# A change to a kernel

A Trainium2 kernel in Tile. Each change is traced through the code before it is run; then its result is given, and at the end why.

## The inputs

From the reference program:

~~~python
kernel_name = 'mk_gnn_resnorm_d1_gnn_128_55a191'
def setup_inputs(seed: int = 0):
    np.random.seed(seed)
    _w = jnp.asarray
    def _rec_inputs():
        import jax
        import jax.numpy as jnp
        _gk = jax.random.key(seed)
        x = -1.785e-05 + 0.08841 * jax.random.normal(jax.random.fold_in(_gk, 1), (50000, 128), jnp.float32)
        _s = jax.random.randint(jax.random.fold_in(_gk, 2), (400000,), 0, 50000, jnp.int32)
        _d = jax.random.randint(jax.random.fold_in(_gk, 3), (400000,), 0, 50000, jnp.int32)
        _loop = jnp.arange(50000, dtype=jnp.int32)
        src = jnp.concatenate([_s, _d, _loop])
        dst = jnp.concatenate([_d, _s, _loop])
        _o = jnp.argsort(dst, stable=True)
        src = src[_o]
        dst = dst[_o]
        edge_type_16 = jax.random.randint(jax.random.fold_in(_gk, 12), (850000,), 0, 16, jnp.int32)
        return x, src, dst, edge_type_16
    x, src, dst, edge_type_16 = _rec_inputs()
    def _L0_gnn_setup():
        import jax, jax.numpy as jnp
        import numpy as np
        N_ENT = 50000
        N_REL = 16
        N_BASES = 8
        H_DIM = 128
        N_EDGES = 800000
        def _rgcn_layer(h, src, dst, rel, basis, w_comp, loop_w, bias):
            W = jnp.einsum('rb,bio->rio', w_comp, basis)
            seg = dst.astype(jnp.int32) * N_REL + rel.astype(jnp.int32)
            agg = jax.ops.segment_sum(h[src], seg, num_segments=N_ENT * N_REL)
            agg = agg.reshape(N_ENT, N_REL, -1)
            msg = jnp.einsum('nri,rio->no', agg, W)
            out = msg + h @ loop_w + bias
            return jax.nn.relu(out)
        key = jax.random.key(seed)
        ks = jax.random.split(key, 12)
        s = 1.0 / np.sqrt(H_DIM)
        inp = {'entity_emb': jax.random.normal(ks[0], (N_ENT, H_DIM), jnp.float32) * s, 'basis1': jax.random.normal(ks[1], (N_BASES, H_DIM, H_DIM), jnp.float32) * s, 'w_comp1': jax.random.normal(ks[2], (N_REL, N_BASES), jnp.float32) * (1.0 / np.sqrt(N_BASES)), 'loop_w1': jax.random.normal(ks[3], (H_DIM, H_DIM), jnp.float32) * s, 'bias1': jnp.zeros((H_DIM,), jnp.float32), 'basis2': jax.random.normal(ks[4], (N_BASES, H_DIM, H_DIM), jnp.float32) * s, 'w_comp2': jax.random.normal(ks[5], (N_REL, N_BASES), jnp.float32) * (1.0 / np.sqrt(N_BASES)), 'loop_w2': jax.random.normal(ks[6], (H_DIM, H_DIM), jnp.float32) * s, 'bias2': jnp.zeros((H_DIM,), jnp.float32), 'src': jax.random.randint(ks[7], (N_EDGES,), 0, N_ENT, jnp.int32), 'dst': jax.random.randint(ks[8], (N_EDGES,), 0, N_ENT, jnp.int32), 'rel_type': jax.random.randint(ks[9], (N_EDGES,), 0, N_REL, jnp.int32)}
        return inp
    _L0_gnn_all = _L0_gnn_setup()
    _L0_gnn_in = {k: v for k, v in _L0_gnn_all.items() if k in ('basis1', 'w_comp1', 'loop_w1', 'bias1', 'basis2', 'w_comp2', 'loop_w2', 'bias2', )}
    del _L0_gnn_all
    return {
        "x": x,
        "src": src,
        "dst": dst,
        "edge_type_16": edge_type_16,
        "L0_gnn_basis1": _L0_gnn_in["basis1"],
        "L0_gnn_w_comp1": _L0_gnn_in["w_comp1"],
        "L0_gnn_loop_w1": _L0_gnn_in["loop_w1"],
        "L0_gnn_bias1": _L0_gnn_in["bias1"],
        "L0_gnn_basis2": _L0_gnn_in["basis2"],
        "L0_gnn_w_comp2": _L0_gnn_in["w_comp2"],
        "L0_gnn_loop_w2": _L0_gnn_in["loop_w2"],
        "L0_gnn_bias2": _L0_gnn_in["bias2"],
    }
~~~

## The kernel

This version passes the check below. Parts that the changes do not touch are left out, as marked.

~~~python
from contextlib import ExitStack
import concourse.bass as bass
import concourse.tile as tile
from concourse import mybir
from concourse._compat import with_exitstack
from concourse.bass import ds
F32 = mybir.dt.float32
I32 = mybir.dt.int32
BF16 = mybir.dt.bfloat16
U8 = mybir.dt.uint8
U16 = mybir.dt.uint16
AF = mybir.ActivationFunctionType
OP = mybir.AluOpType
AX = mybir.AxisListType
PSUM = bass.MemoryType.PSUM
DRAM = bass.MemoryType.DRAM
P = 128
EPR = 850000
ROW = 10
WN = 12
K = P // WN
S = K * WN
RUN = 672
HALF = K // 2
LIVE = HALF * P
BITS = 6
LK = 64
LBITS = 10
FETCH = 2
AT = 8
PER = 5
Q = AT // 2
BANK = 512
WEIGHTS = AT * PER * 8
BITS_AT_ONCE = BANK - WEIGHTS
RING = 6
J = 4
NEAR = 128
BATCH = 4
LAG = BATCH + 2
EPS = 1e-5
def divisor(n, most):
    return max(d for d in range(1, most + 1) if n % d == 0)
@with_exitstack
def tile_rgcn_resnorm(
    ctx: ExitStack,
    tc: tile.TileContext,
    x: bass.AP,
    edges: bass.AP,
    row_last: bass.AP,
    basis1: bass.AP,
    w_comp1: bass.AP,
    loop_w1: bass.AP,
    bias1: bass.AP,
    basis2: bass.AP,
    w_comp2: bass.AP,
    loop_w2: bass.AP,
    bias2: bass.AP,
    out: bass.AP,
):
    nc = tc.nc
    N, D = x.shape
    NR, NB = w_comp1.shape
    E = edges.shape[1] // 3
    R, M = -(-E // RUN), E - N
    C = -(-M // (K * P))
    NG = -(-R // P)
    GN, NGR = J * P, -(-N // (J * P))
    T = P // NR // 2
    ROWS = list(range(0, 2 * C, P)) if 2 * C <= P else [0, *range(P - 8, 2 * C, P)]
    NP = NG * P * LIVE
    def needed(j):
        end = min(2 * C, ROWS[j + 1] if j + 1 < len(ROWS) else 2 * C) * LIVE
        return min(NG - 1, -(-(end + LIVE) * E // (M * RUN * P)) - 1) if j else 0
    assert D == P and N >= P and edges.shape[0] == 1 and AT * NR == P and PER * NB * WN <= BANK and 2 * K * NB + NB * NR + NR + 1 <= WEIGHTS and WN <= NR and K <= T * J and PER == HALF and S <= P and C >= 4 and M > 0 and N % C == 0 and N % J == 0 and J * D == BANK and C % BATCH == 1 and C > 4 * BATCH and RUN - LK // 2 == LIVE and 2 * C <= NG * P and N <= 1 << 16 and E % ROW == 0
    full, rest = divmod(N, P)
    U = divisor(full, 15)
    assert E < 1 << 24 and 2 * N < 1 << 24
    dram = ctx.enter_context(tc.tile_pool(name="dram", bufs=1, space=DRAM))
    H1 = dram.tile([N, D], F32, name="H1")
    FULL = dram.tile([2 * NP, 2], F32, name="FULL")
    NL = -(-(N + LK) // GN) * GN
    LREL = dram.tile([2 * NL, 1], I32, name="LREL")
    consts = ctx.enter_context(tc.tile_pool(name="consts", bufs=1))
    ps_c = ctx.enter_context(tc.tile_pool(name="ps_c", bufs=1, space=PSUM))
    col = consts.tile([P, P], F32, name="col")
    nc.gpsimd.iota(col, pattern=[[1, P]], base=0, channel_multiplier=0, allow_small_or_imprecise_dtypes=True)
    part = consts.tile([P, 1], F32, name="part")
    nc.gpsimd.iota(part, pattern=[[0, 1]], base=0, channel_multiplier=1, allow_small_or_imprecise_dtypes=True)
    ident = consts.tile([P, P], F32, name="ident")
    nc.vector.tensor_scalar(ident, col, part, None, op0=OP.is_equal)
    fixed = ps_c.tile([P, BANK], F32, name="fixed")
    table = fixed[:, 2 * K * NB : 2 * K * NB + NB * NR].rearrange("p (b r) -> p b r", b=NB)
    of_rel = fixed[:, WEIGHTS - NR - 1 : WEIGHTS]
    nc.vector.tensor_copy(of_rel, col[:, : NR + 1])
    grid = of_rel[:, :WN]
    eps = consts.tile([P, 1], F32, name="eps")
    nc.vector.memset(eps, EPS)
    COMP, BASIS, LOOP, BIAS = [], [], [], []
    def weighed():
        for n, (basis, w_comp, loop_w, bias) in enumerate(
            ((basis1, w_comp1, loop_w1, bias1), (basis2, w_comp2, loop_w2, bias2))
        ):
            bs = consts.tile([P, NB, D], F32, name=f"basis{n}")
            nc.scalar.dma_start(bs, basis.rearrange("b i o -> i b o"))
            BASIS.append(bs)
            wc = consts.tile([P, NR, NB], F32, name=f"comp{n}")
            nc.scalar.dma_start(
                wc, bass.AP(tensor=w_comp.tensor, offset=w_comp.offset, ap=[[0, P], [NB, NR], [1, NB]])
            )
            COMP.append(wc)
            lw = consts.tile([P, D], F32, name=f"loop{n}")
            nc.scalar.dma_start(lw, loop_w)
            LOOP.append(lw)
            b = consts.tile([P, D], F32, name=f"bias{n}")
            nc.scalar.dma_start(b, bass.AP(tensor=bias.tensor, offset=bias.offset, ap=[[0, P], [1, D]]))
            BIAS.append(b)
    ps_a = ctx.enter_context(tc.tile_pool(name="ps_a", bufs=2, space=PSUM))
    ps_o = ctx.enter_context(tc.tile_pool(name="ps_o", bufs=3, space=PSUM))
    ps_n = ctx.enter_context(tc.tile_pool(name="ps_n", bufs=2, space=PSUM))
    def gather(to, of, idx):
        return nc.gpsimd.indirect_dma_start(
            out=to, out_offset=None, in_=of, in_offset=bass.IndirectOffsetOnAxis(ap=idx, axis=0)
        )
    def turned(h, m, sb):
        tp = ps_o.tile([P, BANK], F32, name="po")
        nc.tensor.transpose(tp[:, :m], h, ident[:m, :m])
        hT = sb.tile([P, P], F32, name="hT")
        nc.scalar.copy(hT[:, :m], tp[:, :m])
        return hT[:, :m]
    def column(j, first, ap):
        return bass.AP(tensor=edges.tensor, offset=edges.offset + j * E + first, ap=ap)
    rows = [consts.tile([P, D], F32, name=f"g{i}") for i in range(RING * PER)]
    src = consts.tile([P, 2 * C * HALF], I32, name="src")
    key = consts.tile([P, 2 * C * HALF], U8, name="key")
    rel = consts.tile([P, 2 * C * HALF], U8, name="rel")
    node4 = consts.tile([P, C], F32, name="node4")
    which = consts.tile([P, C, J], U8, name="which")
    col4 = consts.tile([P, P], F32, name="col4")
    nc.gpsimd.iota(col4, pattern=[[J, P]], base=0, channel_multiplier=0, allow_small_or_imprecise_dtypes=True)
    first_of = consts.tile([1, C], F32, name="first_of")
    apart_by = consts.tile([P, 1], F32, name="apart_by")
    bad = consts.tile([1, 1], I32, name="bad")
    squares = consts.tile([P, NG], F32, name="squares")
    odd = consts.tile([P, 1], F32, name="odd")
    picked = consts.tile([P, 5 * NG + len(ROWS) + 2], F32, name="picked")
    ones = consts.tile([P, P], F32, name="ones")
    place = consts.tile([P, RUN], F32, name="place")
    bit = fixed[:, WEIGHTS:].bitcast(I32)
    spread = [consts.tile([HALF, S], F32, name=f"spread{h}") for h in range(2)]
    within = consts.tile([P, 1], F32, name="within")
    odd_i = consts.tile([P, 1], I32, name="odd_i")
    nc.gpsimd.iota(odd_i, pattern=[[0, 1]], base=0, channel_multiplier=1)
    nc.vector.tensor_scalar(odd_i, odd_i, 1, None, op0=OP.bitwise_and)
    nc.vector.tensor_copy(odd, odd_i)
    nc.vector.tensor_scalar(apart_by, odd, float(NP), None, op0=OP.mult)
# ... lines 157 to 160 left out
    def set_up(pool):
        for h in range(2):
# ... lines 163 to 169 left out
            ahead = pool.tile([HALF, S], F32, name="ahead")
            nc.vector.tensor_scalar(ahead, spread[h], 0.0, None, op0=OP.is_ge)
            nc.vector.scalar_tensor_tensor(spread[h], spread[h], float(WN), ahead, op0=OP.is_lt, op1=OP.mult)
        later = pool.tile([HALF, 1], F32, name="later")
        nc.vector.tensor_scalar(later, part[:HALF], float(HALF), None, op0=OP.add)
        po = ps_o.tile([P, BANK], F32, name="po")
        nc.tensor.matmul(po[:S, :1], spread[0], part[:HALF], start=True, stop=False)
        nc.tensor.matmul(po[:S, :1], spread[1], later, start=False, stop=True)
        nc.vector.scalar_tensor_tensor(within[:S], po[:S, :1], float(-WN), part[:S], op0=OP.mult, op1=OP.add)
        yield
        none = pool.tile([P, NL // P], I32, name="none")
# ... lines 181 to 183 left out
        yield
    def read(j, to, first, step, length):
        whole = max(0, min(P, (E - length - first) // step + 1))
        at = j * E + first
        if whole:
            nc.sync.dma_start(
                to[:whole], bass.AP(tensor=edges.tensor, offset=edges.offset + at, ap=[[step, whole], [1, length]])
            )
        for row in range(whole, P):
            left = min(E - first - row * step, length)
            if left > 0:
                nc.sync.dma_start(
                    to[row : row + 1, :left],
                    bass.AP(tensor=edges.tensor, offset=edges.offset + at + row * step, ap=[[left, 1], [1, left]]),
                )
    def closed_up(word, low, last, bits, wanted=None):
        for b in range(bits):
            step = 1 << b
            end = last - step
            if wanted is not None:
                end = min(end, wanted + (1 << bits) - (2 << b))
            for a in range(0, end, BITS_AT_ONCE):
                k = min(BITS_AT_ONCE, end - a)
                nc.vector.tensor_scalar(
                    bit[:, :k], word[:, a + step : a + step + k], 1 << low + b, None, op0=OP.bitwise_and
                )
                moved = nc.vector.copy_predicated(word[:, a : a + k], bit[:, :k], word[:, a + step : a + step + k])
            yield moved
    def runs(g, pool, asked):
        r0 = g * P
        m = min(P, R - r0)
        word = pool.tile([P, RUN], I32, name="word")
        d_i = pool.tile([P, RUN + 1], I32, name="d_i")
        r_i = pool.tile([P, RUN], I32, name="r_i")
        ends = r0 * RUN + P * RUN + 1 > E
        if ends:
            nc.vector.memset(word, 0)
            nc.vector.memset(d_i, N)
            nc.vector.memset(r_i, 0)
        read(1, d_i, r0 * RUN, RUN, RUN + 1)
        read(0, word, r0 * RUN, RUN, RUN)
        read(2, r_i, r0 * RUN, RUN, RUN)
        s_i = pool.tile([P, RUN], I32, name="s_i")
# ... lines 227 to 229 left out
        if g:
            yield
        halves = word.bitcast(U16).rearrange("p (e h) -> p e h", h=2)
        quarters = word.bitcast(U8).rearrange("p (e q) -> p e q", q=4)
        first = pool.tile([P, 1], F32, name="run_first")
        nc.vector.tensor_copy(first, d_i[:, 0:1])
        k_f = pool.tile([P, RUN], F32, name="k_f")
        nc.vector.tensor_scalar(k_f, d_i[:, :RUN], first, None, op0=OP.subtract)
        filled = nc.scalar.copy(quarters[:, :, 3], r_i)
        loop = pool.tile([P, RUN], F32, name="loop_f")
        nc.vector.tensor_tensor(loop, d_i[:, 1:], d_i[:, :RUN], op=OP.subtract)
        nc.vector.scalar_tensor_tensor(quarters[:, :, 2], loop, 0.0, k_f, op0=OP.is_equal, op1=OP.mult)
        loops = pool.tile([P, 1], F32, name="loops")
        nc.vector.tensor_tensor(loops, d_i[:, RUN:], d_i[:, 0:1], op=OP.subtract)
        taken = pool.tile([P, 1], F32, name="taken")
        if ends:
            nc.vector.tensor_scalar(taken, part, float(m - 1), float(RUN), op0=OP.is_lt, op1=OP.mult)
            some = pool.tile([P, 1], F32, name="some")
            nc.vector.tensor_scalar(
                some, part, float(m - 1), float(min(RUN, E - (r0 + m - 1) * RUN)), op0=OP.is_equal, op1=OP.mult
            )
            nc.vector.tensor_add(taken, taken, some)
            nc.vector.tensor_tensor(taken, taken, loops, op=OP.subtract)
        else:
            nc.vector.tensor_scalar(taken, loops, -1.0, float(RUN), op0=OP.mult, op1=OP.add)
        to = pool.tile([P, 1], F32, name="to")
        nc.vector.scalar_tensor_tensor(to, part, float(RUN), first, op0=OP.mult, op1=OP.subtract)
        nc.vector.tensor_scalar(to, to, float(r0 * RUN), 0.0, op0=OP.add, op1=OP.max)
        to_i = pool.tile([P, 1], I32, name="to_i")
        nc.vector.scalar_tensor_tensor(to_i, to, float(NP - LIVE), apart_by, op0=OP.min, op1=OP.add)
        full = pool.tile([P, LIVE, 2], F32, name="full")
        nc.vector.memset(full, 0.0)
        for h in range(2):
            nc.sync.dma_start(
                FULL[h * NP + r0 * LIVE : h * NP + (r0 + P) * LIVE].rearrange("(p e) w -> p e w", e=LIVE), full
            )
        yield filled
        yield from closed_up(word, 16, RUN, BITS)
        real = pool.tile([P, LIVE], F32, name="real")
        nc.vector.tensor_scalar(real, place[:, :LIVE], taken, None, op0=OP.is_lt)
        nc.vector.tensor_tensor(full[:, :, 0], halves[:, :LIVE, 0], real, op=OP.mult)
        both = pool.tile([P, LIVE], F32, name="both")
        nc.vector.scalar_tensor_tensor(
            both, quarters[:, :LIVE, 3], float(1 << 16), quarters[:, :LIVE, 2], op0=OP.mult, op1=OP.add
        )
        nc.vector.scalar_tensor_tensor(full[:, :, 1], both, first, real, op0=OP.add, op1=OP.mult)
        yield
        nc.gpsimd.indirect_dma_start(
            out=FULL,
            out_offset=bass.IndirectOffsetOnAxis(ap=to_i[:m], axis=0),
            in_=full[:m].rearrange("p e w -> p (e w)"),
            in_offset=None,
        )
        yield
        yield from loops_of(g, pool, m, d_i, k_f, r_i, loop, loops, asked)
        nc.vector.scalar_tensor_tensor(
            k_f, loop, 1.0, loop, op0=OP.mult, op1=OP.mult, accum_out=squares[:, g : g + 1]
        )
        yield
        itself = s_i.bitcast(F32)
# ... lines 290 to 298 left out
        nc.vector.tensor_scalar(
            picked[:, 5 * g + 2 : 5 * g + 3], loops, float((1 << BITS) - 1), None, op0=OP.is_le
        )
        before = [ROWS[j + 1] for j in range(len(ROWS) - 1) if needed(j) < g]
        nc.vector.tensor_scalar(
            picked[0:1, 5 * g + 3 : 5 * g + 4],
            d_i[0:1, 0:1],
            float(r0 * RUN - max(before, default=0) * LIVE),
            None,
            op0=OP.is_le,
        )
        yield
    def loops_of(g, pool, m, d_i, k_f, r_i, loop, loops, asked):
        word = pool.tile([P, RUN], I32, name="l_word")
        halves = word.bitcast(U16).rearrange("p (e h) -> p e h", h=2)
        nc.scalar.activation(halves[:, :, 0], r_i, AF.Identity, bias=1.0)
        nc.vector.tensor_tensor(k_f, place, k_f, op=OP.subtract)
        yield
        nc.vector.tensor_tensor(halves[:, :, 1], k_f, loop, op=OP.mult)
        yield
        yield from closed_up(word, 16, RUN, LBITS, LK)
        rel = pool.tile([P, LK], I32, name="l_rel")
        nc.vector.scalar_tensor_tensor(
            rel, col[:, :LK], loops, halves[:, :LK, 0], op0=OP.is_lt, op1=OP.mult
        )
        to = pool.tile([P, 1], I32, name="l_to")
        nc.vector.scalar_tensor_tensor(to, odd, float(NL), d_i[:, 0:1], op0=OP.mult, op1=OP.add)
        yield
        nc.vector.tensor_scalar(picked[0:1, 5 * g + 4 : 5 * g + 5], d_i[0:1, 0:1], float(asked()), None, op0=OP.is_ge)
        nc.gpsimd.indirect_dma_start(
            out=LREL,
            out_offset=bass.IndirectOffsetOnAxis(ap=to[:m], axis=0),
            in_=rel[:m],
            in_offset=None,
        )
        yield
    def rows_of(j, pool):
        r0 = ROWS[j]
        m = (ROWS[j + 1] if j + 1 < len(ROWS) else 2 * C) - r0
        parts = [pool.tile([P, LIVE, 2], F32, name=name) for name in ("full", "parts")]
        for h in range(2):
# ... lines 340 to 345 left out
        srcf = pool.tile([P, LIVE], F32, name="both")
        nc.vector.tensor_tensor(srcf[:m], parts[0][:m, :, 0], parts[1][:m, :, 0], op=OP.add)
        node = pool.tile([P, RUN], I32, name="word")[:, :LIVE]
        nc.vector.tensor_tensor(node[:m], parts[0][:m, :, 1], parts[1][:m, :, 1], op=OP.add)
        halves = node.bitcast(U16).rearrange("p (e h) -> p e h", h=2)
        yield
        def put(of, to):
            at = to[:, r0 * HALF : (r0 + m) * HALF].rearrange("e (r k) -> e k r", k=HALF)
            for k0 in range(0, HALF, BANK // P):
                n = min(BANK // P, HALF - k0)
                tp = ps_a.tile([P, BANK], F32, name="pa")
                for k in range(n):
# ... lines 358 to 360 left out
                t = tp[:, : n * P].rearrange("e (k r) -> e k r", r=P)[:, :, :m]
                if to is src:
                    placed = nc.vector.tensor_scalar(at[:, k0 : k0 + n, :], t, float(N - 1), None, op0=OP.min)
                else:
                    placed = nc.scalar.copy(at[:, k0 : k0 + n, :], t)
            return placed
        placed = put(srcf, src)
        begin = pool.tile([P, HALF], F32, name="begin")
        tiles = halves[:m, :, 0].rearrange("p (k e) -> p k e", e=P)
        nc.vector.tensor_copy(begin[:m], tiles[:, :, 0])
        keyf = pool.tile([P, RUN], I32, name="l_word").bitcast(F32)[:, :LIVE]
# ... lines 372 to 377 left out
        if (r0 + m) * LIVE > M:
            last = pool.tile([P, 1], F32, name="last")
            nc.vector.tensor_scalar(
                last, part, -float(LIVE), float(M - 1 - r0 * LIVE), op0=OP.mult, op1=OP.add
            )
            beyond = pool.tile([P, LIVE], F32, name="real")
            nc.vector.tensor_scalar(
                beyond[:m], place[:m, :LIVE], last[:m], 64.0, op0=OP.is_gt, op1=OP.mult
            )
            nc.vector.tensor_tensor(keyf[:m], beyond[:m], keyf[:m], op=OP.max)
        relf = pool.tile([P, LIVE], F32, name="relf")
        nc.scalar.copy(relf[:m], halves[:m, :, 1])
        yield placed
        put(keyf, key)
        put(relf, rel)
        yield
        po = ps_o.tile([P, BANK], F32, name="po")
        nc.tensor.transpose(po[:HALF, :m], begin[:m], ident[:m, :m])
        offs = pool.tile([HALF, P], F32, name="offs")
        nc.scalar.copy(offs[:, :m], po[:HALF, :m])
        c0, cs = r0 // 2, m // 2
        half = offs[:, :m].rearrange("k (c h) -> k c h", h=2)
        nc.vector.tensor_copy(first_of[:, c0 : c0 + cs], half[0:1, :, 0])
        yield
        po = ps_o.tile([P, BANK], F32, name="po")
        for h in range(2):
            nc.tensor.matmul(po[:S, :cs], spread[h], half[:, :, h], start=h == 0, stop=h == 1)
        at_i = pool.tile([P, P // 2], I32, name="at_i")
        nc.vector.tensor_scalar(at_i[:S, :cs], po[:S, :cs], within[:S], None, op0=OP.add)
        j_i = pool.tile([P, P // 2], I32, name="j_i")
        nc.vector.tensor_scalar(j_i[:S, :cs], at_i[:S, :cs], J - 1, None, op0=OP.bitwise_and)
        yield
        nc.vector.tensor_tensor(node4[:S, c0 : c0 + cs], at_i[:S, :cs], j_i[:S, :cs], op=OP.subtract)
# ... lines 411 to 427 left out
    def count_up(pool):
        last = 5 * NG + len(ROWS)
        off = pool.tile([1, C], F32, name="off_all")
        even = pool.tile([1, C], F32, name="even")
# ... lines 432 to 439 left out
        for i, (most, op) in enumerate(((-NEAR, OP.is_ge), (NEAR, OP.is_le))):
# ... lines 441 to 449 left out
        pick = pool.tile([P, 2], F32, name="pick")
        nc.vector.tensor_reduce(pick[:, 0:1], squares, AX.X, OP.add)
        nc.vector.tensor_reduce(pick[:, 1:2], picked, AX.X, OP.add)
        total = ps_o.tile([P, BANK], F32, name="po")
        nc.tensor.matmul(total[:1, :2], ones[:, 0:1], pick, start=True, stop=True)
        off = pool.tile([1, 2], F32, name="off2")
# ... lines 456 to 460 left out
    def normed(t, k, m, to, sb):
        st = sb.tile([P, k, 6], F32, name="st")
        mv = sb.tile([P, k, 2], F32, name="mv")
        for j in range(k):
            nc.vector.bn_stats(st[:m, j, :], t[:, j, :])
            nc.vector.bn_aggr(mv[:m, j, :], st[:m, j, :])
        sd = sb.tile([P, k], F32, name="sd")
        nc.scalar.activation(sd[:m], mv[:m, :, 1], AF.Sqrt, bias=eps[:m])
        yield
        rs = sb.tile([P, k], F32, name="rs")
        nc.vector.reciprocal(rs[:m], sd[:m])
        nm = sb.tile([P, k], F32, name="nm")
        nc.vector.scalar_tensor_tensor(nm[:m], mv[:m, :, 0], -1.0, rs[:m], op0=OP.mult, op1=OP.mult)
        yield
        for j in range(k):
            nc.scalar.activation(to[:, j, :], t[:, j, :], AF.Identity, bias=nm[:m, j : j + 1], scale=rs[:m, j : j + 1])
    def chunked():
        with (
            tc.tile_pool(name="pr", bufs=1) as pr,
            tc.tile_pool(name="hp", bufs=2) as hp,
            tc.tile_pool(name="sb", bufs=3) as sb,
        ):
            def ks(c):
                return min(K, -(-M // P) - c * K)
            ALONE = C - BATCH - 1
            def nodes(g):
                return min(GN, N - g * GN) // J
            def first(g):
                return max(0, -(-(g * GN - NEAR) // (N // C)) - 1)
            def final(g):
                return min(C - 1, ((g + 1) * GN - 1 + NEAR) // (N // C))
            def of_group(of, g):
                return of[g * GN : g * GN + nodes(g) * J, :].rearrange("(p j) d -> p j d", j=J)
            def summed_over(kinds, k):
                terms = hp.tile([P, T * J, NB, NR], F32, name="terms", bufs=1)[:, :k]
                nc.vector.tensor_tensor(
                    terms,
                    kinds[:, :, None, :].to_broadcast([P, k, NB, NR]),
                    table[:, None, :, :].to_broadcast([P, k, NB, NR]),
                    op=OP.mult,
                )
                return terms
            def weights(c):
                k = ks(c) + (ks(c + 1) if c + 1 < C else 0)
                kinds = hp.tile([P, 2 * K, NR], BF16, name="kinds", bufs=1)[:, :k]
                nc.vector.tensor_tensor(
                    kinds,
                    of_rel[:, None, :NR].to_broadcast([P, k, NR]),
                    rel[:, c * K : c * K + k, None].to_broadcast([P, k, NR]),
                    op=OP.is_equal,
                )
                for at in range(0, k, K):
                    k1 = min(K, k - at)
                    terms = summed_over(kinds[:, at : at + k1], k1)
                    pm = fixed[:, at * NB : (at + K) * NB].rearrange("p (k b) -> p k b", b=NB)
                    nc.vector.tensor_reduce(pm[:, :k1], terms, AX.X, OP.add)
                    weighed_for[c + at // K] = pm
                    yield
            def loop_weights(g, n):
                few = min(T, NGR - g)
                which_rel = hp.tile([P, 2, T, J], I32, name="lrel", bufs=1)
# ... lines 522 to 531 left out
                both = hp.tile([P, 2, T * J, NR], BF16, name="both_kinds", bufs=1)
# ... lines 533 to 544 left out
                lw = hp.tile([P, T * J, NB], F32, name="lw")
                nc.vector.tensor_reduce(lw[:, : few * J], terms, AX.X, OP.add)
                yield lw.rearrange("p (t j) b -> p j t b", t=T)
            def from_itself(g, of, n):
                m = nodes(g)
                h = sb.tile([P, J, D], F32, name="h_own", bufs=1)
# ... lines 551 to 559 left out
                po = ps_o.tile([P, BANK], F32, name="po")
# ... lines 561 to 564 left out
                hT = sb.tile([P, J, P], F32, name="hT", bufs=2)
                nc.scalar.copy(hT[:, :, :m], po.rearrange("p (j e) -> p j e", j=J)[:, :, :m])
                hTs[g] = hT
                yield
                ls = sb.tile([P, J, D], F32, name="ls")
                lss[g] = ls
                few = BANK // D
                if g == 0:
                    nc.vector.tensor_copy(by[:, NB, :], BIAS[n])
                for j in range(J):
                    for b in range(0, NB, few):
                        hb = ps_o.tile([P, BANK], F32, name="po")
# ... lines 577 to 589 left out
                        if b + few < NB:
                            yield
                    nc.vector.tensor_reduce(ls[:m, j, :], by[:m].rearrange("p b d -> p d b"), AX.X, OP.add)
                    yield
            def slots(c, k, aT, n):
                for _ in range(NB):
                    yield
                ps = ps_o.tile([P, BANK], F32, name="po")
                for b in range(NB):
                    nc.tensor.matmul(
                        ps[: k * WN, :D], aT[:, b, : k * WN], BASIS[n][:, b, :], start=b == 0, stop=b == NB - 1
                    )
                yield spread_out(c, ps[:, :D])
            def spread_out(c, of):
                k = ks(c) * WN
                st = sb.tile([P, J, D], F32, name="slots", bufs=BATCH)
                nc.vector.tensor_tensor(
                    st[:k],
                    of[:k, None, :].to_broadcast([k, J, D]),
                    which[:k, c, :, None].to_broadcast([k, J, D]),
                    op=OP.mult,
                )
                return st
            def slots_of_batch(c, aT, st, n):
                for _ in range(2):
                    yield
                ps = ps_o.tile([P, BANK], F32, name="po")
# ... lines 617 to 620 left out
                by_slot = sb.tile([P, BATCH * S], F32, name="by_slot", bufs=1)
                nc.scalar.copy(by_slot, ps[:, : BATCH * S])
                for _ in range(NB - 2):
                    yield
                po = ps_o.tile([P, BANK], F32, name="po")
# ... lines 626 to 634 left out
            def masks_of(c):
                k, masks = ks(c) * WN, []
                for g in range(NGR):
                    if first(g) <= c <= final(g):
                        own = sb.tile([P, P], F32, name=f"own{g % 2}", bufs=2)
                        nc.vector.tensor_scalar(
                            own[:k], col4[:k], node4[:k, c : c + 1], float(-g * GN), op0=OP.subtract, op1=OP.is_equal
                        )
                        masks.append((g, own[:k]))
                return masks
            def to_nodes(c, n):
                k, ended = ks(c) * WN, []
                of = st.pop(c)
                for g, own in masks.pop(c):
                    m = nodes(g)
                    if c == first(g):
                        sums[g] = ps_n.tile([P, BANK], F32, name="pn")
                        if n:
                            xw = xws[g] = sb.tile([P, J, D], F32, name="xw", bufs=2)
                            nc.sync.dma_start(xw[:m], of_group(x, g))
                    nc.tensor.matmul(
                        sums[g],
                        own,
                        of[:k].rearrange("s j d -> s (j d)"),
# ... lines 659 to 661 left out
                    if c == first(g):
                        hT = hTs.pop(g)
                        for j in range(J):
                            nc.tensor.matmul(
                                sums[g][:m, j * D : (j + 1) * D], hT[:, j, :m], LOOP[n], start=False, stop=False
                            )
                    if c == final(g):
                        ended.append(g)
                return ended
            def finish(g, n):
                m = nodes(g)
                ls = lss.pop(g)[:m]
                nc.vector.tensor_tensor(ls, sums.pop(g)[:m].rearrange("p (j d) -> p j d", j=J), ls, op=OP.add)
                if n == 0:
                    yield
                    nc.scalar.activation(ls, ls, AF.Relu)
                    nc.sync.dma_start(of_group(H1, g), ls)
                else:
                    nc.vector.scalar_tensor_tensor(ls, ls, 0.0, xws.pop(g)[:m], op0=OP.max, op1=OP.add)
                    yield
                    yield from normed(ls, J, m, ls, sb)
                    nc.sync.dma_start(of_group(out, g), ls)
                yield
            def done(steps):
                for _ in steps:
                    pass
            loaded, stored = [0], [1]
            rest_of_set_up = set_up(pr)
            next(rest_of_set_up)
            first_runs = runs(0, pr, lambda: 0)
            filled = next(first_runs)
            for _ in range(BITS + 2):
                next(first_runs)
            first_rows = rows_of(0, pr)
            next(first_rows)
            placed = next(first_rows)
            beginning = ExitStack()
            beginning.enter_context(tc.issue_after(placed.ins))
            with tc.issue_after(filled.ins):
                weighed()
            done(rest_of_set_up)
            done(first_rows)
            ready = [0]
            def later_rows():
                g = 0
                for j in range(1, len(ROWS)):
                    while g < needed(j):
                        g += 1
                        yield from runs(g, pr, lambda: loaded[0])
                        stored[0] = g + 1
                    yield from rows_of(j, pr)
                    ready[0] = j
                while g < NG - 1:
                    g += 1
                    yield from runs(g, pr, lambda: loaded[0])
                    stored[0] = g + 1
            coming = later_rows()
            ordered = ExitStack()
            ordered.enter_context(tc.manual_schedule(engines={mybir.EngineType.PE, mybir.EngineType.Pool, mybir.EngineType.DVE, mybir.EngineType.Activation}))
            for n, of in enumerate((x, H1)):
                weighed_for = {}
                aTs, st, hots, masks, sums, lss, xws, hTs, lws, ending = {}, {}, {}, {}, {}, {}, {}, {}, [], []
                by = hp.tile([P, NB + 1, D], F32, name="by", bufs=1)
                def hot_of(c):
                    pm = weighed_for.pop(c)
                    own = hp.tile([P, K, WN], BF16, name="own")
                    nc.vector.tensor_tensor(
                        own[:, : ks(c)],
                        grid[:, None, :].to_broadcast([P, ks(c), WN]),
                        key[:, c * K : c * K + ks(c), None].to_broadcast([P, ks(c), WN]),
                        op=OP.is_equal,
                    )
                    hot = hp.tile([P, K, NB, WN], F32, name="hot", bufs=3)
                    nc.vector.tensor_tensor(
                        hot[:, : ks(c)],
                        pm[:, : ks(c), :, None].to_broadcast([P, ks(c), NB, WN]),
                        own[:, : ks(c), None, :].to_broadcast([P, ks(c), NB, WN]),
                        op=OP.mult,
                    )
                    return hot
                def sum_up(c):
                    at = c % BATCH * S
                    for st[c] in slots(c, ks(c), aTs[c // BATCH][:, :, at : at + S], n):
                        yield
                def added_in(c):
                    if c < ALONE + 2:
                        return [c - LAG] if c >= LAG else []
                    at = ALONE - BATCH + 2 * (c - ALONE - 2)
                    return [at, at + 1] if c < C else list(range(at, C))
                def own_of_all():
                    for g in range(NGR):
                        while now[0] < min(first(g) + LAG - 5, C - LAG - 2):
                            yield
                        if n == 0 and g % T == 0:
                            end = min(N, (g + T) * GN)
                            while stored[0] < min(NG, -(-(end + NEAR) * E // (N * RUN * P))):
                                next(coming)
                            loaded[0] = end
                        yield from from_itself(g, of, n)
                        made[0] = g + 1
                def add(c):
                    for g in to_nodes(c, n):
                        assert made[0] > g
                        ending.append(finish(g, n))
                def beside(t, c, owning, summing, weighing):
                    if t == 2:
                        next(weighing, None)
                    if t in (0, 5, 7):
                        next(owning, None)
                    if c < ALONE + 2:
                        if t in (1, 3, 6, 9):
                            next(summing, None)
                    elif 1 <= t <= 4:
                        for _ in range(NB // 4):
                            next(summing, None)
                        if t == 4:
                            done(summing)
                            if c == C - 1:
                                done(sum_up(c - 1))
                    if t in (2, 6, 9) and ending:
                        if next(ending[0], 0) == 0:
                            ending.pop(0)
                    if t == 8:
                        for one in added_in(c):
                            add(one)
                tiles = -(-M // P)
                def row_of(t):
                    turn, k = divmod(n * tiles + t, RING * PER)
                    return rows[k if turn % 2 == 0 else k // PER * PER + PER - 1 - k % PER]
                def fetch(some):
                    for t in some:
                        if t < tiles:
                            gather(row_of(t), of, src[:, t : t + 1])
                now, made = [0], [0]
                owning = own_of_all()
                for c in range(C):
                    now[0] = c
                    if n == 0 and c:
                        next(coming, None)
                        while ready[0] + 1 < len(ROWS) and 2 * min(C, c + FETCH + 5) > ROWS[ready[0] + 1]:
                            next(coming)
                    if c == 0:
                        fetch(range(RING * PER))
                        nc.vector.tensor_copy(table, COMP[n].rearrange("p r b -> p b r"))
                        weighing = weights(0)
                        done(weighing)
                        hots[0] = hot_of(0)
                        hots[1] = hot_of(1)
                        if n == 0:
                            done(first_runs)
                    if c % 2 == 0 and c + 2 < C:
                        weighing = weights(c + 2)
                    hot = hots.pop(c)
                    if c % BATCH == 0:
                        aTs[c // BATCH] = hp.tile([P, NB, BATCH * S], F32, name="aT")
                    aT, place_of = aTs[c // BATCH], c % BATCH * S
                    if c >= ALONE + 2:
                        if c == ALONE + 2:
                            done(summing)
                        summing = sum_up(c - 2)
                    elif c % BATCH == 0:
                        summing = slots_of_batch(c - BATCH, aTs[c // BATCH - 1], st, n) if c else iter(())
                    for k in range(0, K, PER):
                        m = min(PER, ks(c) - k)
                        if m > 0:
                            pa = ps_a.tile([P, BANK], F32, name="pa")
                        for i in range(PER):
# ... lines 829 to 833 left out
                                    start=True,
                                    stop=True,
                                )
                            if i == m - 1:
                                at = c * K + k + RING * PER
                                fetch(range(at, at + PER))
                                nc.scalar.copy(
                                    aT[:, :, place_of + k * WN : place_of + (k + m) * WN].rearrange(
                                        "d b (i w) -> d i b w", w=WN
                                    ),
                                    pa[:, : m * NB * WN].rearrange("d (i b w) -> d i b w", i=m, w=WN),
                                )
                            beside(k + i, c, owning, summing, weighing)
                    if c + 2 < C:
                        hots[c + 2] = hot_of(c + 2)
                    for one in added_in(c + 1) if c + 1 < C else ():
                        masks[one] = masks_of(one)
                    if n == 0 and c == 3:
                        beginning.close()
                    if n == 0 and c == C - 1:
                        done(coming)
                        count_up(pr)
                done(owning)
                for one in added_in(C):
                    masks[one] = masks_of(one)
                    if one == C - 1:
                        done(sum_up(one))
                    add(one)
                for each in ending:
                    done(each)
            ordered.close()
    def summed():
        L1 = dram.tile([N, D], F32, name="L1")
        L2 = dram.tile([N, D], F32, name="L2")
        with tc.tile_pool(name="io", bufs=2) as io, tc.tile_pool(name="sbf", bufs=2) as sb:
            before = io.tile([P, P], F32, name="before", bufs=1)
            nc.vector.tensor_scalar(before, col, part, None, op0=OP.is_lt)
            def components(rl, p, n):
                hot = sb.tile([P, ROW, NR], F32, name="hot")
# ... lines 873 to 878 left out
                each = sb.tile([P, ROW, NB, NR], F32, name="each", bufs=1)
# ... lines 880 to 885 left out
                comp = sb.tile([P, ROW, NB], F32, name="comp")
                nc.vector.tensor_reduce(comp[:p], each[:p], AX.X, OP.add)
                return comp[:p]
            def load(of, n0, k, m, name):
                t = io.tile([P, U, D], F32, name=name)
                nc.sync.dma_start(t[:m, :k, :], of[ds(n0, k * m), :].rearrange("(j p) d -> p j d", p=m))
                return t
            def looped(h, n, L, m, n0):
                op = ps_n.tile([P, BANK], F32, name="pn")[:, :D]
                nc.tensor.matmul(op[:m], turned(h, m, sb), LOOP[n], start=True, stop=True)
                s = sb.tile([P, D], F32, name="sl")
                nc.vector.tensor_add(s[:m], op[:m], BIAS[n][:m])
                nc.sync.dma_start(L[ds(n0, m), :], s[:m])
            def hidden_looped(s, xt, m, n0):
                t = sb.tile([P, D], F32, name="tf")
                nc.scalar.activation(t[:m], s, AF.Relu)
                nc.sync.dma_start(H1[ds(n0, m), :], t[:m])
                looped(t[:m], 1, L2, m, n0)
            def norm(s, xt, m, n0):
                t = sb.tile([P, D], F32, name="tf")
                nc.vector.scalar_tensor_tensor(t[:m], s, 0.0, xt, op0=OP.max, op1=OP.add)
                for _ in normed(t[:m, None, :], 1, m, t[:m, None, :], sb):
                    pass
                nc.sync.dma_start(out[ds(n0, m), :], t[:m])
            def nodes(of, then, also=None):
                def body(n0, k, m):
                    ht = load(of, n0, k, m, "ht")
                    xt = load(also, n0, k, m, "xf") if also is not None else None
                    for j in range(k):
                        then(ht[:m, j, :], xt[:m, j, :] if xt is not None else None, m, n0 + j * m)
                with tc.For_i(0, full // U, 1) as i:
                    body(i * (U * P), U, P)
                if rest:
                    body(full * P, 1, rest)
            def added(h, n, L):
                def block(r0, p):
                    raw = io.tile([P, 3, ROW], I32, name="raw_f")
# ... lines 923 to 927 left out
                    sr = io.tile([P, ROW], I32, name="sr_f")
                    nc.vector.tensor_copy(sr[:p], raw[:p, 0, :])
                    to = io.tile([P, ROW], I32, name="to_f")
                    nc.vector.tensor_copy(to[:p], raw[:p, 1, :])
                    tf = io.tile([P, ROW], F32, name="tf_f")
                    nc.vector.tensor_copy(tf[:p], raw[:p, 1, :])
                    comp = components(raw[:p, 2, :], p, n)
                    for e in range(ROW):
                        g = sb.tile([P, D], F32, name="g_f")
                        gather(g[:p], h, sr[:p, e : e + 1])
                        gT = turned(g[:p], p, sb)
                        msg = sb.tile([P, D], F32, name="msg")
                        for b in range(NB):
                            if b % (BANK // D) == 0:
                                mb = ps_a.tile([P, BANK], F32, name="pa")
# ... lines 943 to 956 left out
                        tp = ps_o.tile([P, BANK], F32, name="po")
                        nc.tensor.transpose(tp[:p, :p], at.to_broadcast([p, p]), ident[:p, :p])
                        same = sb.tile([P, P], F32, name="same")
                        nc.vector.tensor_scalar(same[:p, :p], tp[:p, :p], at, None, op0=OP.is_equal)
                        scr = sb.tile([P, P], F32, name="scr_f")
                        nb = sb.tile([P, 1], F32, name="nb")
# ... lines 963 to 965 left out
                        late = sb.tile([P, 1], F32, name="late")
                        nc.vector.tensor_scalar(late[:p], nb[:p], 0.0, float(N), op0=OP.is_gt, op1=OP.mult)
                        write = sb.tile([P, 1], I32, name="write")
                        nc.vector.tensor_add(write[:p], late[:p], at)
                        op = ps_n.tile([P, BANK], F32, name="pn")[:, :D]
                        nc.tensor.matmul(op[:p], same[:p, :p], msg[:p], start=True, stop=True)
                        old = sb.tile([P, D], F32, name="old")
                        gather(old[:p], L, to[:p, e : e + 1])
                        new = sb.tile([P, D], F32, name="new")
# ... lines 975 to 996 left out
_BASIS = ["basis1", "w_comp1", "loop_w1", "bias1", "basis2", "w_comp2", "loop_w2", "bias2"]
def build(arrays):
    import concourse.bacc as _bacc
    nc = _bacc.Bacc("TRN2", target_bir_lowering=False, num_devices=1)
    args = [
        nc.dram_tensor(name, a.shape, mybir.dt.from_np(a.dtype), kind="ExternalInput").ap()
        for name, a in arrays.items()
    ]
    args.append(nc.dram_tensor("out_0_dram", arrays["in_x_dram"].shape, F32, kind="ExternalOutput").ap())
    with tile.TileContext(nc) as tc:
        tile_rgcn_resnorm(tc, *args)
    return nc
def laid_out(inputs):
    import numpy as np
    src, dst, rel = (np.asarray(inputs[k]).reshape(-1, EPR) for k in ("src", "dst", "edge_type_16"))
    arrays = {
        "x": np.asarray(inputs["x"]),
        "edges": np.concatenate([src, dst, rel], axis=1),
        "row_last": dst[:, -1],
    } | {k: np.asarray(inputs[f"L0_gnn_{k}"]) for k in _BASIS}
    return {f"in_{k}_dram": np.ascontiguousarray(a) for k, a in arrays.items()}
def kernel(**inputs):
    from concourse.bass_utils import run_bass_kernel_spmd as _run
    arrays = laid_out(inputs)
    nc = build(arrays)
    r = _run(nc, [arrays], core_ids=[0])
    return r.results[0]["out_0_dram"]
~~~

## The check

Each version is built for the chip and then run in the instruction-level simulator with its race detector on. The run must end, and the outputs must be finite and agree with the reference within bounds. A version can fail by a data race, a semaphore race, a deadlock, NaN or inf, wrong values, a read of memory that it has not written, or a refusal by the build. The simulator fills memory that was never written with NaN and refuses most reads of bytes that still belong to an earlier tile. Tile gives a tile its slot at its first write; tiles of one tag take their slots in the order in which the code first writes them, while other ready work may be reordered; a deadlock over slots is found when the kernel is built.

## Change 1, to the kernel above

~~~diff
--- before.py
+++ after.py
@@ -38,6 +38,7 @@
 NEAR = 128
 BATCH = 4
 LAG = BATCH + 2
+FIRST = 16
 EPS = 1e-5
 def divisor(n, most):
     return max(d for d in range(1, most + 1) if n % d == 0)
@@ -67,7 +68,7 @@
     NG = -(-R // P)
     GN, NGR = J * P, -(-N // (J * P))
     T = P // NR // 2
-    ROWS = list(range(0, 2 * C, P)) if 2 * C <= P else [0, *range(P - 8, 2 * C, P)]
+    ROWS = list(range(0, 2 * C, P)) if 2 * C <= P else [0, FIRST, *range(P - 8, 2 * C, P)]
     NP = NG * P * LIVE
     def needed(j):
         end = min(2 * C, ROWS[j + 1] if j + 1 < len(ROWS) else 2 * C) * LIVE
@@ -96,6 +97,8 @@
     grid = of_rel[:, :WN]
     eps = consts.tile([P, 1], F32, name="eps")
     nc.vector.memset(eps, EPS)
+    warm = consts.tile([P, 1], F32, name="warm")
+    nc.scalar.copy(warm, eps)
     COMP, BASIS, LOOP, BIAS = [], [], [], []
     def weighed():
         for n, (basis, w_comp, loop_w, bias) in enumerate(
@@ -196,18 +199,19 @@
                     to[row : row + 1, :left],
                     bass.AP(tensor=edges.tensor, offset=edges.offset + at + row * step, ap=[[left, 1], [1, left]]),
                 )
-    def closed_up(word, low, last, bits, wanted=None):
+    def closed_up(word, low, last, bits, wanted=None, within=None):
         for b in range(bits):
             step = 1 << b
             end = last - step
             if wanted is not None:
                 end = min(end, wanted + (1 << bits) - (2 << b))
-            for a in range(0, end, BITS_AT_ONCE):
-                k = min(BITS_AT_ONCE, end - a)
+            mask, most = (bit, BITS_AT_ONCE) if within is None else (within, RUN)
+            for a in range(0, end, most):
+                k = min(most, end - a)
                 nc.vector.tensor_scalar(
-                    bit[:, :k], word[:, a + step : a + step + k], 1 << low + b, None, op0=OP.bitwise_and
+                    mask[:, :k], word[:, a + step : a + step + k], 1 << low + b, None, op0=OP.bitwise_and
                 )
-                moved = nc.vector.copy_predicated(word[:, a : a + k], bit[:, :k], word[:, a + step : a + step + k])
+                moved = nc.vector.copy_predicated(word[:, a : a + k], mask[:, :k], word[:, a + step : a + step + k])
             yield moved
     def runs(g, pool, asked):
         r0 = g * P
@@ -264,7 +268,9 @@
                 FULL[h * NP + r0 * LIVE : h * NP + (r0 + P) * LIVE].rearrange("(p e) w -> p e w", e=LIVE), full
             )
         yield filled
-        yield from closed_up(word, 16, RUN, BITS)
+        yield from closed_up(
+            word, 16, RUN, BITS, within=None if g else pool.tile([P, RUN], I32, name="l_word")
+        )
         real = pool.tile([P, LIVE], F32, name="real")
         nc.vector.tensor_scalar(real, place[:, :LIVE], taken, None, op0=OP.is_lt)
         nc.vector.tensor_tensor(full[:, :, 0], halves[:, :LIVE, 0], real, op=OP.mult)
@@ -276,8 +282,8 @@
         yield
         nc.gpsimd.indirect_dma_start(
             out=FULL,
-            out_offset=bass.IndirectOffsetOnAxis(ap=to_i[:m], axis=0),
-            in_=full[:m].rearrange("p e w -> p (e w)"),
+            out_offset=bass.IndirectOffsetOnAxis(ap=to_i, axis=0),
+            in_=full.rearrange("p e w -> p (e w)"),
             in_offset=None,
         )
         yield
@@ -327,8 +333,8 @@
         nc.vector.tensor_scalar(picked[0:1, 5 * g + 4 : 5 * g + 5], d_i[0:1, 0:1], float(asked()), None, op0=OP.is_ge)
         nc.gpsimd.indirect_dma_start(
             out=LREL,
-            out_offset=bass.IndirectOffsetOnAxis(ap=to[:m], axis=0),
-            in_=rel[:m],
+            out_offset=bass.IndirectOffsetOnAxis(ap=to, axis=0),
+            in_=rel,
             in_offset=None,
         )
         yield
@@ -671,13 +677,14 @@
             def finish(g, n):
                 m = nodes(g)
                 ls = lss.pop(g)[:m]
-                nc.vector.tensor_tensor(ls, sums.pop(g)[:m].rearrange("p (j d) -> p j d", j=J), ls, op=OP.add)
+                total = sums.pop(g)[:m].rearrange("p (j d) -> p j d", j=J)
+                nc.vector.tensor_tensor(total if n else ls, total, ls, op=OP.add)
                 if n == 0:
                     yield
                     nc.scalar.activation(ls, ls, AF.Relu)
                     nc.sync.dma_start(of_group(H1, g), ls)
                 else:
-                    nc.vector.scalar_tensor_tensor(ls, ls, 0.0, xws.pop(g)[:m], op0=OP.max, op1=OP.add)
+                    nc.vector.scalar_tensor_tensor(ls, total, 0.0, xws.pop(g)[:m], op0=OP.max, op1=OP.add)
                     yield
                     yield from normed(ls, J, m, ls, sb)
                     nc.sync.dma_start(of_group(out, g), ls)
@@ -808,7 +815,8 @@
                         hots[0] = hot_of(0)
                         hots[1] = hot_of(1)
                         if n == 0:
-                            done(first_runs)
+                            for _ in range(LBITS + 3):
+                                next(first_runs)
                     if c % 2 == 0 and c + 2 < C:
                         weighing = weights(c + 2)
                     hot = hots.pop(c)
@@ -837,6 +845,8 @@
                             if i == m - 1:
                                 at = c * K + k + RING * PER
                                 fetch(range(at, at + PER))
+                                if n == 0 and c == 0 and k == 0:
+                                    done(first_runs)
                                 nc.scalar.copy(
                                     aT[:, :, place_of + k * WN : place_of + (k + m) * WN].rearrange(
                                         "d b (i w) -> d i b w", w=WN
~~~

### Trace

1. The hunks, in order.
- `FIRST = 16`: new constant.
- `ROWS`: gains a boundary at 16; touches `needed`, the width of `picked`, `rows_of`, `before`, `later_rows`.
- `warm`: new [P,1] consts tile, ScalarE copy of `eps`.
- `closed_up`: optional SBUF mask `within`, chunk width RUN instead of `BITS_AT_ONCE`.
- `runs`: for g = 0 the mask is a new tile of tag `l_word` in `pr` (bufs=1).
- Scatter to `FULL`: all 128 rows of `to_i` and `full` instead of `[:m]`.
- Scatter to `LREL`: all 128 rows of `to` and `rel`.
- `finish`: for n = 1 the sum is written into the `pn` PSUM tile and read back from it.
- c == 0: 13 steps of `first_runs` instead of all of them.
- The rest of `first_runs` is traced after the first refill `fetch`.

2. Numbers. E = 850000, N = 50000, K = 10, HALF = 5, LIVE = 640, M = 800000. R = ceil(850000/672) = 1265, C = 625, NG = 10, NP = 1280·640 = 819200. NL = ceil(50064/512)·512 = 50176. ROWS goes from [0, 120, 248, …, 1144] (10 entries) to [0, 16, 120, …, 1144] (11 entries).

3. Does the new block of rows read `FULL` before it is scattered? `rows_of(0)` now has m = 16. `needed(1)`: end = 120·640 = 76800; (76800+640)·850000/(800000·672·128) = 0.957, ceil 1, minus 1 gives 0. So `rows_of(1)` (r0 = 16, m = 104) needs only group 0, which holds about 86016·16/17 ≈ 80950 edges, above 76800. `needed(2)`: 249·640·1.0625/86016 = 1.97, giving 1, which the old j = 1 also gave. All r0 and m are even, so `c0, cs` are (0, 8), (8, 52), (60, 64).

4. Does a consumer run ahead of the 16 rows? Sixteen rows are chunks 0 to 7, tiles 0 to 79. At c = 0 the fetches reach at = 0+5+30, tiles up to 39, and `weights(2)` reads `rel` up to column 39. The guard is `2 * min(C, c + FETCH + 5) > ROWS[ready[0] + 1]`. At c = 1, 16 > 16 is false; fetches reach tile 49 and `hot_of(3)` reads key up to 39. At c = 2, 18 > 16 drains `rows_of(1)`. By c = 54 the bound 122 > 120 forces the next block as before.

5. The check columns. `picked` widens to 63 with `len(ROWS)`, and `last` follows the same term. For g = 1, `before` collects ROWS[1] = 16 and ROWS[2] = 120; its maximum is 120, the old value. How `rows_of` and `count_up` write and total their columns is left out.

6. `warm`. `nc.vector.memset(eps, EPS)` precedes the copy, and Tile tracks that read-after-write across engines. Both operands are fp32 SBUF; nothing reads `warm`.

7. The mask of tag `l_word`: can the single slot cycle? Trace order: the mask is written and read in six `closed_up` steps, all traced by `for _ in range(BITS + 2): next(first_runs)` (six moves, the yield after `full`, the yield after the scatter). Then `rows_of(0)` writes `keyf` under `l_word`; it depends on the scatter, which depends on the mask's last reader. `loops_of(0)` writes its `word` next, after `put(keyf, key)` is traced. Each holder is finished without the next. At b = 0, end = 671 and `mask[:, :671]` is written in full by `bitwise_and` before `copy_predicated` reads it.

8. Is `copy_predicated` legal with the mask in SBUF? The Trainium skill page "VectorE: DVE Perf Modes" says the back end refuses `CopyPredicated` when its SBUF inputs start on different partitions. Mask and `word` both start at partition 0, so that rule and the quadrant hang do not apply. The in-place shift reads step elements above the write, in one ascending 671-wide pass; a two-input op has no two-port split.

9. Splitting `first_runs`. After eight steps the generator stands at the yield after the scatter. `loops_of` yields 2 + 10 + 1 = 13 times up to the yield after `to`, matching `LBITS + 3`. What remains includes a `picked` column, the LREL scatter and `squares`. `beside(0, 0, …)` calls `next(owning)`; first(0) = 0, so `own_of_all` yields while `now[0] < 1`. `from_itself(0)` and its read of `LREL` come at c = 1, after `done(first_runs)` at c = 0, i = 4. `next(coming)` also starts at c = 1, so the `pr` tags `full`, `word`, `l_word` are handed to `rows_of(1)` only after their group-0 readers are traced.

10. The full-height scatters differ only for g = 9: r0 = 1152, m = 113, rows 113 to 127 are padding. `ends` holds, so `d_i` is preset to N, `word` and `r_i` to 0; every row of `to_i`, `full`, `to`, `rel` is computed on 128 partitions and written. For padding: `first` = 50000, `loops` = 0, `taken` = 0, so `real` = 0 and `full` is zero.

11. Where do the padded `FULL` rows land? to = p·672 − 50000 + 774144. p = 113: 800080; each step adds 672; p = 127: 809488, below the cap NP − LIVE = 818560. Odd rows add NP. Each row spans 640 entries, so the destinations are distinct and disjoint. Row 112 starts at edge 849408 with first about 49965, to ≈ 799443, even copy, ending near 800083; the next even row, 114, starts at 800752. Row 111 is odd, starts near 798810 and ends near 799450, below 800080. Real edges end at 799999, and zeros land on a zero-filled region.

12. The padded `LREL` rows. `to` = 50000 for even rows and 100176 for odd rows, 64 words each; the end 100240 is under 2·NL = 100352. Seven even and eight odd rows repeat an index within one DMA. The Trainium skill page "DMA: Bandwidth & Descriptors" warns that indices should be unique and that a repeated row keeps one writer's data. All these writers carry zero, since `col < loops` is false for loops = 0. Row 112 covers about 49965 to 50029 and overlaps them from 50000; its loop count is about 35, reaching node N−1, so its entries from 50000 on are zero too. Values survive any winner; whether the detector flags overlap inside one instruction, the Trainium skill does not say.

13. `finish`, n = 1. `tensor_tensor(total, total, ls)` has one PSUM input, fp32 output, exact in-place; `scalar_tensor_tensor(ls, total, …, xw)` has one PSUM input. The page "PSUM — Partial Sum Buffer" allows one PSUM tensor input and 4-byte writes. Both ops are consecutive on VectorE before the yield, so `pn` (bufs=2) is released one instruction later, and it waits only on `xw`, whose DMA was already required. No matmul follows on that tile. For n = 0 the output stays `ls`.

14. Weighing. No certain fault was found. The riskiest new access is the LREL scatter with repeated padding indices; `rel = (col < loops) * halves` makes every overlapping write zero, within one DMA. Next come the unseen count in `count_up` and the extra `l_word` holder, whose order closes in step 7. The version is expected to pass.

Verdict before the run: it passes the check (chance of passing: 70 in 100).

### Result

The version failed with a data race.

~~~text
RaceCondition: Single-core race (core 0)
WRITE(LREL_59) without proper synchronization with prior op WRITE(LREL_59) that updates DMASW3_49 to 6208, but this WRITE only waited on DMASW3_49 >= 6192. Both are SDMA packets (numbered per (queue, engine) ring, over the whole run, in the order their producers registered them): prior is packet #3103 on SWDGE queue 0 (qPoolDynamic) engine 12; current is packet #3105 on SWDGE queue 0 (qPoolDynamic) engine 12: same ring (engine 12), but no packet from #3103 up to (not including) #3105 carries DMB or WB, and a bit on the later packet itself orders nothing before it. Remedy: DMB or WB on the earl [cut]
Prior Instruction I-24070 :  PL DMACopy wait:S[DVE_49]>=4371 out=[dt.int32@LREL_59_set:[[1, 100352], [1, 1]]] in=[dt.int32@l_rel_23993_set:[[64, 128], [1, 64]], dt.int32@l_to_23995_set:[[1, 128], [1, 1]], R[Pool_last_index_24068]] queue=qPoolDynamic mode=Copy oob_is_err=True cce_op=AluOpType.bypass single_packet=False ant_dge_precooked=False  update:S[DMASW3_49]+=16
Current Instruction I-24070 :  PL DMACopy wait:S[DVE_49]>=4371 out=[dt.int32@LREL_59_set:[[1, 100352], [1, 1]]] in=[dt.int32@l_rel_23993_set:[[64, 128], [1, 64]], dt.int32@l_to_23995_set:[[1, 128], [1, 1]], R[Pool_last_index_24068]] queue=qPoolDynamic mode=Copy oob_is_err=True cce_op=AluOpType.bypass single_packet=False ant_dge_precooked=False  update:S[DMASW3_49]+=16
~~~

## Trying a fix

Step 12 found it: group 9's `LREL` scatter repeats padding indices. I-24070 is both prior and current; packets #3103 and #3105 share engine 12's ring, and DMASW3_49 cannot separate 6192 from 6208 inside one DMA. Equal zeros do not help; only `[:m]` rows may be written.

~~~diff
--- before.py
+++ after.py
@@ -334,6 +334,6 @@
         nc.gpsimd.indirect_dma_start(
             out=LREL,
-            out_offset=bass.IndirectOffsetOnAxis(ap=to, axis=0),
-            in_=rel,
+            out_offset=bass.IndirectOffsetOnAxis(ap=to[:m], axis=0),
+            in_=rel[:m],
             in_offset=None,
         )
~~~

With m = 113, rows 113 to 127 leave the `LREL` scatter, so the repeated 50000 and 100176 destinations vanish; groups 0 to 8 still send 128 rows. The full-height `FULL` scatter stays, since its padded destinations are 672 apart and each spans 640 entries. No tile or space is added. The left-out totals in `count_up` and the second layer's PSUM reuse, perhaps not reached before, are the remaining risk. Chance of passing: 88 in 100.

The patched version passed the check.

The run confirms that the padding rows' overlapping `LREL` destinations were the fault. It does not separate the repeated indices from the overlap with real row 112 that step 12 names, since the patch removes both. The patched version was not run on a chip. The patch cures it by removing the colliding writes and adds no order. It gives up the full-height `LREL` scatter. The full-height `FULL` scatter passed only with the other hunks. The try says "only `[:m]` rows may be written"; padding rows with distinct, non-overlapping destinations would also be free of this race.

## Why change 1 failed

Destinations must not overlap within one indirect scatter, because no semaphore wait fits between two of its writes; the Trainium skill page "DMA: Bandwidth & Descriptors" gives this rule. Before the change the `[:m]` slices kept the padding rows out, and `odd` sent neighbouring real rows to separate copies.

By that page one writer's data lands on a chip. `col < loops` makes the colliding words zero, so the values would likely not change (not run).

The trace in hindsight. Step 12 found the repeated indices and cited the uniqueness rule, but it then closed on values, "Values survive any winner", and left the detector's answer open. Step 14 turned that open question into "No certain fault was found."

The unchecked assumption was that equal data, or a single instruction, excuses two unordered writes. A race needs only two unordered accesses to the same memory, at least one of them a write. Even within one ring, a write is not ordered after an earlier packet's write.

The collision follows from the destinations alone, so no schedule avoids it. Step 11 holds on recount: `to` contains `part` times `RUN`, so padded rows stay apart, and the patched version keeps that full-height scatter.

To carry over. When a change drops the row slice from an indirect scatter, compute the destination range of every padding row. Overlapping ranges within one DMA can count as a write race even when all writers carry the same value.
